# A change to a kernel

A Trainium2 kernel in raw Bass. Each change is traced through the code before it is run; then its result is given, and at the end why.

## The kernel

This version passes the check below. Lines that stand in the diff are not repeated here, as marked.

~~~python
import math
from contextlib import ExitStack
import concourse.bass as bass
from concourse import mybir
P = 128
NODES, FEAT, MUL = 3125, 128, 32
EDGES, BASIS, HID = 53125, 10, 100
CHUNKS = -(-NODES // P)
NP = CHUNKS * P
TQ = 4
# ... lines 11 to 17 stand in the diff
SLOTS_C = CHUNKS + LEAD
FLUSH_AT = (1, 4)
# ... lines 20 to 29 stand in the diff
C_DOT = C_AGG / math.sqrt(3.0)
# ... lines 31 to 37 stand in the diff
C_DUE = C_IOTA + WIN
C_COLS = C_DUE + QUADS
def edge_conv_program(nc, x, attr, node_w, consts, fc1_w, fc2_w, src_idx, dst_tiles, dst_quads,
                      edge_at, lengths, y_table, out):
    f32, i32 = mybir.dt.float32, mybir.dt.int32
    ALU = mybir.AluOpType
    ACT = mybir.ActivationFunctionType
    AX = mybir.AxisListType
    ctx = ExitStack()
    with ctx:
        def sb(name, shape, dt=f32):
            return ctx.enter_context(nc.sbuf_tensor(name, shape, dt))
        def pb(name):
            return ctx.enter_context(nc.psum_tensor(name, [P, 512], f32))
        def sem(name):
            return ctx.enter_context(nc.semaphore(name))
        out_sb = sb("out_sb", [P, SLOTS_C, FEAT])
# ... lines 55 to 69 stand in the diff
        w_sb = sb("w_sb", [P, W_COLS])
        c_sb = sb("c_sb", [P, C_COLS])
        ones = sb("ones", [P, P])
        fc1_sb = sb("fc1_sb", [BODY * BASIS, BODY, HID])
        fc2_sb = sb("fc2_sb", [HID, P])
        len_sb = sb("len_sb", [BODY * BASIS, (TURNS + 1) * QE])
        idx_sb = sb("idx_sb", [P, TILES + AHEAD * TQ], i32)
        idx_now = sb("idx_now", [P, SLOTS, TQ], i32)
        dst_sb = sb("dst_sb", [P, TILES + TQ], i32)
        dst_rel = sb("dst_rel", [P, TILES + TQ])
        ea_sb = sb("ea_sb", [P, TILES + TQ, NK])
        dq_sb = sb("dq_sb", [QUADS, QE], i32)
        q_min = sb("q_min", [QUADS, 1])
        q_max = sb("q_max", [QUADS, 1])
        q_span = sb("q_span", [QUADS, 1])
        diag = sb("diag", [QUADS, 2, QUADS])
        base_row = sb("base_row", [1, 1 + QUADS], i32)
        span_top = sb("span_top", [P, 1])
        rounds_sb = sb("rounds_sb", [P, 1], i32)
        slack = sb("slack", [P, QUADS])
        slack_min = sb("slack_min", [P, 1])
        one_round = sb("one_round", [P, 1])
# ... lines 92 to 98 stand in the diff
        blank = sb("blank", [P, 1, 1])
        stage_sb = sb("stage_sb", [P, NK, P])
        fc1_ps = [pb(f"fc1_ps{i}") for i in range(2)]
        w_ps = [pb(f"w_ps{i}") for i in range(2)]
# ... lines 103 to 108 stand in the diff
        s_const = sem("s_const")
        s_fc = sem("s_fc")
        s_idx = sem("s_idx")
        s_dst = sem("s_dst")
        s_dq = sem("s_dq")
        s_ea = sem("s_ea")
        s_len = sem("s_len")
        s_ones = sem("s_ones")
        s_zero = sem("s_zero")
        s_chain = sem("s_chain")
# ... lines 119 to 127 stand in the diff
        s_y = sem("s_y")
        s_ysb = sem("s_ysb")
        s_table = sem("s_table")
        s_self = sem("s_self")
        s_skip = sem("s_skip")
        s_wscaled = sem("s_wscaled")
        idx_staged = sem("idx_staged")
        y_free = sem("y_free")
        quads_begun = sem("quads_begun")
        gathered = [sem(f"gathered{j}") for j in range(SLOTS)]
        fc1_done = sem("fc1_done")
        silu_done = sem("silu_done")
        fc2_done = sem("fc2_done")
        sel_done = sem("sel_done")
        prod_a_done = sem("prod_a_done")
        prod_b_done = sem("prod_b_done")
        agg_done = sem("agg_done")
        summed = sem("summed")
        moved = sem("moved")
        s_blank = sem("s_blank")
        s_again = sem("s_again")
        staged = sem("staged")
        stages = sem("stages")
        cleared = sem("cleared")
        mapped = sem("mapped")
        flushed = sem("flushed")
        s_out = sem("s_out")
# ... lines 155 to 167 stand in the diff
            def load_x(i):
# ... lines 169 to 180 stand in the diff
            for g, (c, n) in enumerate(GROUPS):
                sp.wait_ge(s_ysb, g + 1)
                sp.dma_start(y_rows[:, c:c + n, :], y_sb[:, c:c + n, :]).then_inc(s_table, 16)
            sp.wait_ge(s_again, 2)
            rounds = nc.sync.value_load(rounds_sb[0:1, 0:1], min_val=1, max_val=NP)
            first = nc.sync.value_load(again[0:1, 0:1], min_val=LEAD, max_val=LEAD + LAST_FLUSHED)
            count = nc.sync.value_load(again[0:1, 1:2], min_val=CHUNKS - LAST_FLUSHED, max_val=CHUNKS)
            with nc.sync.Fori(0, rounds) as r:
                with nc.sync.Fori(0, TURNS) as b:
                    turn = r * TURNS + b
                    sp.wait_ge(flushed, turn * 2 + 3)
                    sp.wait_ge(s_out, turn * 16 + 16)
                    sp.dma_start(out_rows[:, bass.ds(b * 2, 2), :],
                                 out_sb[:, bass.ds(b * 2, 2), :]).then_inc(s_out, 16)
            stores = rounds * TURNS + 1
            with nc.sync.Fori(0, count) as k:
                sp.wait_ge(flushed, rounds * (TURNS * 2) + k + 2)
                sp.wait_ge(s_out, stores * 16 + k * 16)
                c = last_chunks(first + k)
                sp.dma_start(out_rows[:, bass.ds(c, 1), :],
                             out_sb[:, bass.ds(c, 1), :]).then_inc(s_out, 16)
            sp.wait_ge(s_out, stores * 16 + count * 16)
# ... lines 203 to 264 stand in the diff
            rounds = nc.scalar.value_load(rounds_sb[0:1, 0:1], min_val=1, max_val=NP)
            with nc.scalar.Fori(0, rounds) as r:
# ... lines 267 to 276 stand in the diff
            def link(ins):
                links[0] += 1
# ... lines 279 to 321 stand in the diff
            link(nc.vector.tensor_tensor(q_span[:, :], q_max[:, :], q_min[:, :], ALU.subtract))
            dve.wait_ge(s_const, 16)
            for a, ends in enumerate((q_min, q_span)):
# ... lines 325 to 332 stand in the diff
            nc.vector.tensor_scalar(base_row[:, 1:], win_ps[0:1, 0:QUADS], float(LEAD * P), None, ALU.add)
            nc.vector.tensor_tensor(slack[:, :], win_ps[:, 0:QUADS], c_sb[:, C_DUE:C_DUE + QUADS],
                                    ALU.subtract)
            link(nc.vector.tensor_reduce(span_top[:, :], win_ps[:, QUADS:2 * QUADS], AX.X, ALU.max))
            nc.vector.tensor_scalar(rounds_sb[:, :], span_top[:, :], 1.0 / WIN, ROUND_UP,
                                    ALU.mult, ALU.add).then_inc(s_rounds, 1)
            nc.vector.tensor_scalar(one_round[:, :], span_top[:, :], float(WIN), float(LAST_FLUSHED),
                                    ALU.is_lt, ALU.mult)
            link(nc.vector.tensor_reduce(slack_min[:, :], slack[:, :], AX.X, ALU.min))
            link(nc.vector.scalar_tensor_tensor(complete[:, :], slack_min[:, :], 0.0, one_round[:, :],
                                                ALU.is_ge, ALU.mult))
            nc.vector.tensor_scalar(again[:, 0:1], complete[:, :], float(LEAD), None,
# ... lines 345 to 350 stand in the diff
                dst_sb[:, 0:TILES].rearrange("p (q t) -> p q t", t=TQ),
                win_ps[:, 0:QUADS].unsqueeze(2).to_broadcast([P, QUADS, TQ]), ALU.subtract)
            link(nc.vector.tensor_tensor(dst_rel[:, TILES:], dst_sb[:, TILES:],
                                         win_ps[:, 0:1].to_broadcast([P, TQ]), ALU.subtract))
            link(nc.vector.tensor_scalar(dst_rel[:, TILES:], dst_rel[:, TILES:], float(WIN), None,
                                         ALU.subtract))
            dve.wait_ge(s_nw, 16)
            nc.vector.tensor_scalar(w_sb[:, W_SELF:W_AGG], w_sb[:, W_SELF:W_AGG], C_SELF, None,
                                    ALU.mult).then_inc(s_wscaled, 1)
            nc.vector.tensor_scalar(w_sb[:, W_AGG:W_DOT], w_sb[:, W_AGG:W_DOT], C_AGG, None, ALU.mult)
            for lo, hi, scale in ((0, 32, C_AGG), (32, 64, C_DOT), (64, 128, C_DOT)):
                last = nc.vector.tensor_scalar(w_sb[lo:hi, W_DOT:], w_sb[lo:hi, W_DOT:], scale, None,
                                               ALU.mult)
            last.then_inc(s_wscaled, 1)
            def build_sel(col, i):
                for t in range(TQ):
                    last = nc.vector.scalar_tensor_tensor(
                        sel[:, i, t, :, :],
                        iota.unsqueeze(1).to_broadcast([P, NK, WIN]),
                        dst_rel[:, bass.ds(col + t, 1)],
                        ea_sb[:, bass.ds(col + t, 1), :].rearrange("p o k -> p (o k)").unsqueeze(2)
                        .to_broadcast([P, NK, WIN]),
                        ALU.is_equal, ALU.mult)
                last.then_inc(sel_done, 1)
            dve.wait_ge(s_ea, 16)
            build_sel(0, 0)
            for g, (c, n) in enumerate(GROUPS):
                dve.wait_ge(s_self, g + 1)
# ... lines 379 to 390 stand in the diff
                here = agg[:, :, bass.ds(base, WIN)]
                nc.vector.tensor_tensor(
                    here, here, agg_ps[i][:, 0:NK * WIN].rearrange("p (k n) -> p k n", k=NK),
                    ALU.add).then_inc(summed, 1)
            def stage(c, n, adds):
                dve.wait_ge(mapped, n)
                dve.wait_ge(summed, adds)
                dve.sem_inc(stages, 1)
                nc.vector.tensor_copy(stage_sb[:, :, :], agg[:, :, bass.ds(c * P, P)]).then_inc(staged, 1)
                dve.wait_ge(staged, n)
                dve.sem_inc(stages, 1)
                nc.vector.tensor_copy(agg[:, :, bass.ds(c * P, P)],
                                      blank[:, :, :].to_broadcast([P, NK, P])).then_inc(cleared, 1)
                dve.wait_ge(cleared, n)
            def to_output(c, n, turn):
                dve.wait_ge(mapped, n + 1)
                dve.wait_ge(flushed, n)
                dve.wait_ge(s_out, turn * 16 + 16)
                nc.vector.scalar_tensor_tensor(
                    out_sb[:, bass.ds(c, 1), :].rearrange("p o f -> p (o f)"), flush_ps[:, 0:P],
                    attr_all[:, bass.ds(c, 1)], out_sb[:, bass.ds(c, 1), :].rearrange("p o f -> p (o f)"),
                    ALU.mult, ALU.add).then_inc(flushed, 1)
            dve.sem_inc(mapped, 1)
            dve.sem_inc(flushed, 1)
            dve.wait_ge(s_blank, 2)
            rounds = nc.vector.value_load(rounds_sb[0:1, 0:1], min_val=1, max_val=NP)
            first = nc.vector.value_load(again[0:1, 0:1], min_val=LEAD, max_val=LEAD + LAST_FLUSHED)
            count = nc.vector.value_load(again[0:1, 1:2], min_val=CHUNKS - LAST_FLUSHED, max_val=CHUNKS)
            with nc.vector.Fori(0, rounds) as r:
                with nc.vector.Fori(0, TURNS) as b:
                    turn = r * TURNS + b
                    for j in range(BODY):
                        i = j % 2
                        quad = b * BODY + j
                        step = r * QUADS + quad
# ... lines 426 to 435 stand in the diff
                            y[:, :, 0:1, :].to_broadcast([P, TQ, 2, MUL]), ALU.mult)
                        nc.vector.tensor_tensor(
                            pr[:, :, 0, 1:4, :], w[:, :, 2:3, :].to_broadcast([P, TQ, 3, MUL]),
                            y[:, :, 1:4, :], ALU.mult).then_inc(prod_a_done, 1)
                        nc.vector.tensor_tensor(
                            pr[:, :, 1, 1:4, :], w[:, :, 3:4, :].to_broadcast([P, TQ, 3, MUL]),
                            y[:, :, 1:4, :], ALU.mult).then_inc(prod_b_done, 1)
                        add_sums(base, 1 - i, step)
                        build_sel((quad + 1) * TQ, (j + 1) % 2)
                        dve.wait_ge(prod_b_done, step + 1)
                        dve.sem_inc(y_free, 1)
                        for k, at in enumerate(FLUSH_AT):
                            n = turn * 2 + k + 1
                            if j == at:
                                stage(b * 2 + k, n, step + 2)
                            if j == at + 2:
                                to_output(b * 2 + k, n, turn)
                dve.wait_ge(sel_done, (r + 1) * QUADS + 1)
                nc.vector.tensor_scalar(dst_rel[:, :], dst_rel[:, :], float(WIN), None,
                                        ALU.subtract).then_inc(moved, 1)
                nc.vector.tensor_copy(base_row[:, 0:1], base_row[:, QUADS:]).then_inc(moved, 1)
                dve.wait_ge(moved, r * 3 + 2)
                nc.vector.tensor_scalar(base_row[:, 1:], base_row[:, 1:], float(WIN), float(SLOTS_C * P - WIN),
                                        ALU.add, ALU.min).then_inc(moved, 1)
                dve.wait_ge(moved, r * 3 + 3)
            base = nc.vector.value_load(base_row[0:1, 0:1], min_val=0, max_val=SLOTS_C * P - WIN)
            add_sums(base, (QUADS - 1) % 2, rounds * QUADS)
            with nc.vector.Fori(0, count) as k:
                n = rounds * (TURNS * 2) + k + 1
                c = last_chunks(first + k)
                stage(c, n, rounds * QUADS + 2)
# ... lines 467 to 499 stand in the diff
            def fc2(i):
                for t in range(TQ):
                    last = nc.tensor.matmul(w_ps[i][:, t * P:(t + 1) * P], h_sb[:, i, t * P:(t + 1) * P],
                                            fc2_sb[:, :], start=True, stop=True)
                last.then_inc(fc2_done, 1)
            pe.wait_ge(s_fc, 32)
            pe.wait_ge(s_len, 16)
            pe.wait_ge(s_ht, ng)
            fc1(slice(0, QE), 0, 0)
            fc1(slice(0, QE), 1, 1)
            pe.wait_ge(s_ysb, ng)
# ... lines 511 to 516 stand in the diff
                ps = agg_ps[g % 2]
                for k in range(n):
                    last = nc.tensor.matmul(ps[:, k * P:(k + 1) * P], h_t[:, c + k, :],
                                            w_sb[:, W_SELF:W_SELF + P], start=True, stop=True)
                last.then_inc(s_self, 1)
            pe.wait_ge(s_skip, ng)
            def linear(n):
                pe.wait_ge(staged, n)
                pe.wait_ge(flushed, n)
                o = flush_ps[:, 0:P]
                nc.tensor.matmul(o, stage_sb[:, 0, :], w_sb[:, W_AGG:W_AGG + P], start=True, stop=False)
                for d in range(3):
                    cols = o.rearrange("p (k u) -> p k u", k=4)[:, 0:d + 2:d + 1, :]
                    wd = w_sb[:, W_DOT + 64 * d:W_DOT + 64 * (d + 1)].rearrange("p (k u) -> p k u", k=2)
                    last = nc.tensor.matmul(cols, stage_sb[:, 1 + d, :], wd, start=False, stop=(d == 2))
                last.then_inc(mapped, 1)
            pe.wait_ge(s_wscaled, 2)
            pe.wait_ge(s_again, 2)
            rounds = nc.tensor.value_load(rounds_sb[0:1, 0:1], min_val=1, max_val=NP)
            count = nc.tensor.value_load(again[0:1, 1:2], min_val=CHUNKS - LAST_FLUSHED, max_val=CHUNKS)
            with nc.tensor.Fori(0, rounds) as r:
                with nc.tensor.Fori(0, TURNS) as b:
                    for j in range(BODY):
                        i = j % 2
                        step = r * QUADS + b * BODY + j
                        pe.wait_ge(silu_done, step + 2)
                        fc2((j + 1) % 2)
                        fc1(bass.ds((b + (j + 2) // BODY) * QE, QE), (j + 2) % BODY, i)
                        pe.wait_ge(sel_done, step + 1)
                        pe.wait_ge(prod_a_done, step + 1)
                        for t in range(TQ):
                            nc.tensor.matmul(agg_ps[i][:, 0:WIN], prod[:, i, t, 0, :], sel[:, i, t, 0, :],
                                             start=(t == 0), stop=(t == TQ - 1))
                        pe.wait_ge(prod_b_done, step + 1)
                        for t in range(TQ):
                            last = nc.tensor.matmul(agg_ps[i][:, WIN:NK * WIN], prod[:, i, t, 1, :],
                                                    sel[:, i, t, 1:NK, :].rearrange("p k n -> p (k n)"),
                                                    start=(t == 0), stop=(t == TQ - 1))
                        last.then_inc(agg_done, 1)
                        for k, at in enumerate(FLUSH_AT):
                            if j == at + 1:
                                linear((r * TURNS + b) * 2 + k + 1)
            with nc.tensor.Fori(0, count) as k:
                linear(rounds * (TURNS * 2) + k + 1)
def kernel(x, src, dst, edge_attr_10, edge_attr_4, node_vec1, L0_gnn_W_sc0, L0_gnn_W_sc1,
           L0_gnn_W_l10, L0_gnn_W_l11, L0_gnn_W_l20, L0_gnn_W_l21, L0_gnn_W_fc1, L0_gnn_W_fc2):
    import numpy as np
    import concourse.bacc as bacc
    from concourse.bass_utils import run_bass_kernel_spmd
    f = np.float32
    def by_direction(a):
        v = a[:, MUL:].reshape(-1, MUL, 3).transpose(0, 2, 1).reshape(-1, 3 * MUL)
        return np.concatenate([a[:, :MUL], v], axis=1)
    def padded(a, rows):
        o = np.zeros((rows,) + a.shape[1:], a.dtype)
        o[:a.shape[0]] = a
        return o
    def blocks(w0, w1):
        o = np.zeros((FEAT, FEAT), f)
        for k, w in enumerate((w0, w1, w1, w1)):
            o[k * MUL:(k + 1) * MUL, k * MUL:(k + 1) * MUL] = w
        return o
    x, src, dst = np.asarray(x), np.asarray(src), np.asarray(dst)
    ea, lens = np.asarray(edge_attr_4), np.asarray(edge_attr_10)
    w20, w21 = np.asarray(L0_gnn_W_l20), np.asarray(L0_gnn_W_l21)
    E = QUADS * QE
    node_w = np.zeros((FEAT, W_COLS), f)
    node_w[:, W_IN:W_IN + P] = blocks(L0_gnn_W_l10, L0_gnn_W_l11)
    node_w[:, W_SELF:W_SELF + P] = blocks(L0_gnn_W_sc0, L0_gnn_W_sc1)
    node_w[:, W_AGG:W_AGG + P] = blocks(w20[:MUL], w21[MUL:])
    for d in range(3):
        c = W_DOT + 64 * d
        node_w[MUL * (d + 1):MUL * (d + 2), c:c + MUL] = w20[MUL:]
        node_w[:MUL, c + MUL:c + 2 * MUL] = w21[:MUL]
    consts = np.zeros((P, C_COLS), f)
    consts[:, C_IDENT:C_IDENT + P] = np.eye(P, dtype=f)
    consts[:, C_IOTA:C_IOTA + WIN] = np.arange(WIN, dtype=f)
    for turn in range(TURNS):
        for k, at in enumerate(FLUSH_AT):
            consts[:, C_DUE + turn * BODY + at:] = max(0, (turn * 2 + k + 1 - LEAD) * P)
    fc1_w = np.zeros((BODY, BASIS, BODY, HID), f)
    for j in range(BODY):
        fc1_w[j, :, j] = L0_gnn_W_fc1
    def tiles(a, extra):
        t = a.reshape((TILES, P) + a.shape[1:])
        t = t.transpose((1, 0) + tuple(range(2, t.ndim)))
        return np.concatenate([t, t[:, :extra]], axis=1)
    src_p = padded(src, E)
    dst_p = np.concatenate([dst, np.repeat(dst[-1:], E - EDGES)])
# ... lines 606 to 612 stand in the diff
        "fc1_w": fc1_w.reshape(BODY * BASIS, BODY, HID),
        "fc2_w": np.asarray(L0_gnn_W_fc2),
        "src_idx": tiles(src_p, AHEAD * TQ),
        "dst_tiles": tiles(dst_p, TQ),
        "dst_quads": dst_p.reshape(QUADS, QE),
        "edge_at": tiles(padded(ea, E), TQ),
        "lengths": np.concatenate([len_p, len_p[:, :QE]], axis=1),
    }
    arrays = {f"{k}_dram": np.ascontiguousarray(a) for k, a in arrays.items()}
    nc = bacc.Bacc("TRN2", target_bir_lowering=False, num_devices=1)
    args = [nc.dram_tensor(k, a.shape, mybir.dt.from_np(a.dtype), kind="ExternalInput").ap()
            for k, a in arrays.items()]
    y_table = nc.dram_tensor("y_table", (NP, FEAT), mybir.dt.float32, kind="Internal").ap()
    out = nc.dram_tensor("out_dram", (SLOTS_C * P, FEAT), mybir.dt.float32, kind="ExternalOutput").ap()
    edge_conv_program(nc, *args, y_table, out)
    o = run_bass_kernel_spmd(nc, [arrays], core_ids=[0]).results[0]["out_dram"][LEAD * P:LEAD * P + NODES]
    v = o[:, MUL:].reshape(NODES, 3, MUL).transpose(0, 2, 1).reshape(NODES, 3 * MUL)
    return np.concatenate([o[:, :MUL], v], axis=1)
~~~

## The check

Each version is built for the chip and then run in the instruction-level simulator with its race detector on. The run must end, and the outputs must be finite and agree with the reference within bounds. A version can fail by a data race, a semaphore race, a deadlock, NaN or inf, wrong values, a read of memory that it has not written, or a refusal by the build. The simulator fills memory that was never written with NaN and refuses most reads of bytes that still belong to an earlier tile.

## Change 1, to the kernel above

~~~diff
--- before.py
+++ after.py
@@ -11,7 +11,8 @@
 QE = TQ * P
 QUADS = -(-EDGES // QE)
 BODY = 8
-SLOTS = 4
+SLOTS = 8
+EARLY = 4
 TURNS = QUADS // BODY
 TILES = QUADS * TQ
 LEAD = 3
@@ -20,10 +21,13 @@
 LAST_FLUSHED = 2 * TURNS - LEAD
 WIN = 42
 NK = 4
-AHEAD = 2
+AHEAD = 7
+AGG_CUTS = (0, 20, 46, 96)
 LN_EPS = 1e-5
+STD_AT = 4
+WARM = 12
 ROUND_UP = 0.51
-assert QUADS % BODY == 0 and BODY % SLOTS == 0 and SLOTS % 2 == 0
+assert QUADS % BODY == 0 and SLOTS == BODY and EARLY < AHEAD < SLOTS
 C_SELF = math.sin(math.pi / 8) / math.sqrt(MUL)
 C_AGG = (math.cos(math.pi / 8) / math.sqrt(2 * MUL) / math.sqrt(16.0)
          / math.sqrt(HID) / math.sqrt(MUL))
@@ -31,7 +35,10 @@
 C_FC1 = 1.0 / math.sqrt(BASIS)
 BATCHES = [(0, 4), (4, 8), (12, 8), (20, 5)]
 GROUPS = [(c, min(4, CHUNKS - c)) for c in range(0, CHUNKS, 4)]
-BATCH_OF = [next(i for i, (b, m) in enumerate(BATCHES) if b <= c < b + m) for c, _ in GROUPS]
+COLS = CHUNKS + EARLY * TQ
+COL_BATCHES = BATCHES + [(CHUNKS + q * TQ, TQ) for q in range(EARLY)]
+COL_GROUPS = GROUPS + [(CHUNKS + q * TQ, TQ) for q in range(EARLY)]
+BATCH_OF = [next(i for i, (b, m) in enumerate(COL_BATCHES) if b <= c < b + m) for c, _ in COL_GROUPS]
 W_IN, W_SELF, W_AGG, W_DOT = 0, 128, 256, 384
 W_COLS = W_DOT + 3 * 64
 C_IDENT, C_IOTA = 0, 128
@@ -55,15 +62,15 @@
         x_sb = out_sb[:, LEAD:, :]
         attr_all = sb("attr_all", [P, SLOTS_C])
         attr_sb = attr_all[:, LEAD:]
-        stats = sb("stats", [P, CHUNKS, 6])
-        m_sum = sb("m_sum", [P, CHUNKS])
-        m_diff = sb("m_diff", [P, CHUNKS])
-        v_sum = sb("v_sum", [P, CHUNKS])
-        m_sq = sb("m_sq", [P, CHUNKS])
-        shift = sb("shift", [P, CHUNKS])
-        var = sb("var", [P, CHUNKS])
-        std = sb("std", [P, CHUNKS])
-        rstd = sb("rstd", [P, CHUNKS])
+        stats = sb("stats", [P, COLS, 6])
+        m_neg = sb("m_neg", [P, COLS])
+        m_diff = sb("m_diff", [P, COLS])
+        v_sum = sb("v_sum", [P, COLS])
+        m_sq = sb("m_sq", [P, COLS])
+        var = sb("var", [P, COLS])
+        std = sb("std", [P, COLS])
+        rstd = sb("rstd", [P, COLS])
+        y_scale = sb("y_scale", [P, COLS])
         xn = sb("xn", [P, CHUNKS, FEAT])
         h_t = sb("h_t", [P, CHUNKS, P])
         y_sb = xn
@@ -92,7 +99,7 @@
         complete = sb("complete", [P, 1])
         again = sb("again", [P, 2], i32)
         h_sb = sb("h_sb", [HID, 2, QE])
-        y_src = sb("y_src", [P, SLOTS, TQ, FEAT])
+        y_src = sb("y_src", [P, SLOTS, TQ, FEAT + 1])
         prod = sb("prod", [P, 2, TQ, 2, FEAT])
         sel = sb("sel", [P, 2, TQ, NK, WIN])
         agg = sb("agg", [P, NK, SLOTS_C * P])
@@ -103,6 +110,7 @@
         agg_ps = [pb(f"agg_ps{i}") for i in range(2)]
         win_ps = pb("win_ps")
         flush_ps = pb("flush_ps")
+        y_ps = w_ps + agg_ps
         s_x = [sem(f"s_x{i}") for i in range(len(BATCHES))]
         s_attr = sem("s_attr")
         s_nw = sem("s_nw")
@@ -119,9 +127,10 @@
         s_diag = sem("s_diag")
         s_win = sem("s_win")
         s_rounds = sem("s_rounds")
+        s_mean = sem("s_mean")
         s_var = sem("s_var")
         s_std = sem("s_std")
-        s_rstd = sem("s_rstd")
+        s_warm = sem("s_warm")
         s_xn = sem("s_xn")
         s_xt = sem("s_xt")
         s_ht = sem("s_ht")
@@ -155,13 +164,25 @@
         all_stored = sem("all_stored")
         ident = c_sb[:, C_IDENT:C_IDENT + P]
         iota = c_sb[:, C_IOTA:C_IOTA + WIN]
-        x_rows = x.rearrange("(c p) f -> p c f", p=P)
+        x_rows = x[:, 0:FEAT].rearrange("(c p) f -> p c f", p=P)
+        y_early = y_src[:, 0:EARLY, :, :].rearrange("p q t f -> p (q t) f")
+        def columns(chunks, c, n):
+            if c < CHUNKS:
+                return chunks[:, c:c + n, :]
+            return y_early[:, c - CHUNKS:c - CHUNKS + n, 0:FEAT]
         y_rows = y_table.rearrange("(c p) f -> p c f", p=P)
         out_rows = out.rearrange("(c p) f -> p c f", p=P)
         def last_chunks(c):
             return nc.s_assert_within(
                 c, LEAD, SLOTS_C - 1,
                 skip_runtime_bounds_check_because="first + count is SLOTS_C, as both come from one flag")
+        def clear_agg(engine, part):
+            cuts = [c * P // 4 for c in AGG_CUTS] + [SLOTS_C * P]
+            where = agg[:, :, cuts[part]:cuts[part + 1]]
+            if part < 2:
+                engine.memset(where, 0.0).then_inc(s_zero, 1)
+            else:
+                engine.memzero(where).then_inc(s_zero, 1)
         block = ctx.enter_context(nc.Block())
         @block.sync
         def _(sp):
@@ -169,12 +190,11 @@
                 c, n = BATCHES[i]
                 sp.dma_start(x_sb[:, c:c + n, :], x_rows[:, c:c + n, :]).then_inc(s_x[i], 16)
             sp.sem_inc(s_out, 16)
+            sp.dma_start(idx_sb[:, :], src_idx).then_inc(s_idx, 16)
             load_x(0)
             load_x(1)
-            sp.dma_start(c_sb[:, :], consts).then_inc(s_const, 16)
             load_x(2)
             load_x(3)
-            sp.dma_start(dq_sb[:, :], dst_quads).then_inc(s_dq, 16)
             sp.dma_start(fc1_sb[:, :, :], fc1_w).then_inc(s_fc, 16)
             sp.dma_start(ea_sb[:, :, :], edge_at).then_inc(s_ea, 16)
             sp.dma_start(len_sb[:, :], lengths).then_inc(s_len, 16)
@@ -203,62 +223,77 @@
             sp.sem_inc(all_stored, 1)
         @block.gpsimd
         def _(pool):
-            nc.gpsimd.memset(ones[:, :], 1.0).then_inc(s_ones, 1)
             nc.gpsimd.memset(blank[:, :, :], 0.0).then_inc(s_blank, 1)
+            clear_agg(nc.gpsimd, 0)
+            pool.wait_ge(s_idx, 16)
+            for q in range(EARLY):
+                for t in range(TQ):
+                    pool.indirect_dma_start(
+                        y_src[:, q, t, :], None, x[:, :],
+                        bass.IndirectOffsetOnAxis(idx_sb[:, q * TQ + t:q * TQ + t + 1], 0),
+                    ).then_inc(gathered[q], 16)
             nc.gpsimd.memset(out_sb[:, 0:LEAD, :], 0.0).then_inc(s_blank, 1)
-            nc.gpsimd.memset(agg[:, :, :], 0.0).then_inc(s_zero, 1)
+            def gather(j, step):
+                pool.wait_ge(idx_staged, step + 1)
+                pool.wait_ge(y_free, step + 1)
+                pool.sem_inc(quads_begun, 1)
+                slot = (j + EARLY) % SLOTS
+                for t in range(TQ):
+                    pool.indirect_dma_start(
+                        y_src[:, slot, t, 0:FEAT], None, y_table[:, :],
+                        bass.IndirectOffsetOnAxis(idx_now[:, slot, t:t + 1], 0),
+                    ).then_inc(gathered[slot], 16)
             pool.wait_ge(s_rounds, 1)
             rounds = nc.gpsimd.value_load(rounds_sb[0:1, 0:1], min_val=1, max_val=NP)
             pool.wait_ge(s_table, 16 * len(GROUPS))
-            with nc.gpsimd.Fori(0, rounds) as r:
-                with nc.gpsimd.Fori(0, TURNS) as b:
-                    for j in range(BODY):
-                        step = r * QUADS + b * BODY + j
-                        pool.wait_ge(idx_staged, step + 1)
-                        pool.wait_ge(y_free, step + 1)
-                        pool.sem_inc(quads_begun, 1)
-                        for t in range(TQ):
-                            pool.indirect_dma_start(
-                                y_src[:, j % SLOTS, t, :], None, y_table[:, :],
-                                bass.IndirectOffsetOnAxis(idx_now[:, j % SLOTS, t:t + 1], 0),
-                            ).then_inc(gathered[j % SLOTS], 16)
+            with nc.gpsimd.Fori(1, rounds * TURNS) as b:
+                for j in range(BODY):
+                    gather(j, b * BODY + j)
+            for j in range(BODY - EARLY):
+                gather(j, rounds * QUADS + j)
         @block.scalar
         def _(act):
+            act.dma_start(c_sb[:, :], consts).then_inc(s_const, 16)
             act.dma_start(w_sb[:, :], node_w).then_inc(s_nw, 16)
+            act.dma_start(dq_sb[:, :], dst_quads).then_inc(s_dq, 16)
             act.dma_start(attr_all[:, :], attr).then_inc(s_attr, 16)
             act.dma_start(fc2_sb[:, :], fc2_w).then_inc(s_fc, 16)
-            act.dma_start(idx_sb[:, :], src_idx).then_inc(s_idx, 16)
             act.dma_start(dst_sb[:, :], dst_tiles).then_inc(s_dst, 16)
-            def deviations(i):
-                c, n = BATCHES[i]
-                act.wait_ge(s_var, i + 1)
+            nc.scalar.preload_act_table(ACT.Sqrt)
+            clear_agg(nc.scalar, 2)
+            def centre(g):
+                c, n = COL_GROUPS[g]
+                act.wait_ge(s_mean, BATCH_OF[g] + 1)
+                for k in range(c, c + n):
+                    nc.scalar.activation(columns(xn, k, 1), columns(x_sb, k, 1), ACT.Identity,
+                                         bias=m_neg[:, k:k + 1], scale=2.0).then_inc(s_xn, 1)
+            def relu(g):
+                c, n = COL_GROUPS[g]
+                act.wait_ge(s_xt, g + 1)
+                nc.scalar.activation(columns(h_t, c, n),
+                                     fc1_ps[g % 2][:, 0:n * P].rearrange("p (n f) -> p n f", f=P),
+                                     ACT.Relu).then_inc(s_ht, 1)
+            def deviations(c, n, count):
+                act.wait_ge(s_var, count)
                 nc.scalar.activation(std[:, c:c + n], var[:, c:c + n], ACT.Sqrt).then_inc(s_std, 1)
-            def normalise(g):
-                c, n = GROUPS[g]
-                act.wait_ge(s_rstd, BATCH_OF[g] + 1)
-                for k in range(c, c + n):
-                    nc.scalar.activation(xn[:, k, :], x_sb[:, k, :], ACT.Identity, bias=shift[:, k:k + 1],
-                                         scale=rstd[:, k:k + 1]).then_inc(s_xn, 1)
-            def relu(g):
-                c, n = GROUPS[g]
-                act.wait_ge(s_xt, g + 1)
-                nc.scalar.activation(h_t[:, c:c + n, :], fc1_ps[g % 2][:, 0:n * P],
-                                     ACT.Relu).then_inc(s_ht, 1)
-            for g in range(len(GROUPS) + 2):
-                if g < len(GROUPS):
-                    if g == 0 or BATCH_OF[g] != BATCH_OF[g - 1]:
-                        deviations(BATCH_OF[g])
-                    normalise(g)
-                if g >= 2:
-                    relu(g - 2)
+            for g in range(len(COL_GROUPS) + 1):
+                if g < len(COL_GROUPS):
+                    centre(g)
+                if g == STD_AT:
+                    deviations(0, CHUNKS, 1)
+                if g >= 1:
+                    relu(g - 1)
+            deviations(CHUNKS, EARLY * TQ, 2)
             def stage(q_col, slot):
                 nc.scalar.copy(idx_now[:, slot, :], idx_sb[:, q_col]).then_inc(idx_staged, 1)
             def silu(i):
                 nc.scalar.activation(h_sb[:, i, :], fc1_ps[i][0:HID, :], ACT.Silu,
                                      scale=C_FC1).then_inc(silu_done, 1)
             act.wait_ge(s_idx, 16)
-            for q in range(AHEAD):
+            act.sem_inc(idx_staged, BODY)
+            for q in range(EARLY, AHEAD):
                 stage(slice(q * TQ, (q + 1) * TQ), q)
+            clear_agg(nc.scalar, 3)
             act.wait_ge(fc1_done, 1)
             silu(0)
             act.wait_ge(s_rounds, 1)
@@ -267,10 +302,10 @@
                 with nc.scalar.Fori(0, TURNS) as b:
                     for j in range(BODY):
                         step = r * QUADS + b * BODY + j
-                        act.wait_ge(y_free, step + AHEAD + 1)
-                        stage(bass.ds((b * BODY + j + AHEAD) * TQ, TQ), (j + AHEAD) % SLOTS)
                         act.wait_ge(fc1_done, step + 2)
                         silu((j + 1) % 2)
+                        act.wait_ge(y_free, step + BODY + AHEAD + 1 - EARLY)
+                        stage(bass.ds((b * BODY + j + AHEAD) * TQ, TQ), (j + AHEAD) % SLOTS)
         @block.vector
         def _(dve):
             links = [0]
@@ -279,43 +314,49 @@
                 ins.then_inc(s_chain, 1)
                 dve.wait_ge(s_chain, links[0])
             def statistics(i):
-                c, n = BATCHES[i]
+                c, n = COL_BATCHES[i]
+                if c < CHUNKS:
+                    dve.wait_ge(s_x[i], 16)
+                else:
+                    dve.wait_ge(gathered[(c - CHUNKS) // TQ], 16 * TQ)
+                for k in range(c, c + n):
+                    last = nc.vector.bn_stats(stats[:, k, :], columns(x_sb, k, 1).rearrange("p o f -> p (o f)"))
+                link(last)
+                nc.vector.scalar_tensor_tensor(m_neg[:, c:c + n], stats[:, c:c + n, 1], -1.0,
+                                               stats[:, c:c + n, 4], ALU.mult,
+                                               ALU.subtract).then_inc(s_mean, 1)
+            def variances(c, n):
                 cs = slice(c, c + n)
-                dve.wait_ge(s_x[i], 16)
-                for k in range(c, c + n):
-                    last = nc.vector.bn_stats(stats[:, k, :], x_sb[:, k, :])
-                link(last)
                 m0, v0, m1, v1 = (stats[:, cs, k] for k in (1, 2, 4, 5))
-                nc.vector.tensor_tensor(m_sum[:, cs], m0, m1, ALU.add)
-                nc.vector.tensor_tensor(m_diff[:, cs], m0, m1, ALU.subtract)
-                link(nc.vector.tensor_tensor(v_sum[:, cs], v0, v1, ALU.add))
+                nc.vector.tensor_tensor(v_sum[:, cs], v0, v1, ALU.add)
+                link(nc.vector.tensor_tensor(m_diff[:, cs], m0, m1, ALU.subtract))
                 nc.vector.tensor_scalar(v_sum[:, cs], v_sum[:, cs], 1.0 / FEAT, LN_EPS, ALU.mult, ALU.add)
                 link(nc.vector.scalar_tensor_tensor(m_sq[:, cs], m_diff[:, cs], 0.25, m_diff[:, cs],
                                                     ALU.mult, ALU.mult))
                 nc.vector.tensor_tensor(var[:, cs], m_sq[:, cs], v_sum[:, cs], ALU.add).then_inc(s_var, 1)
-            def scales(i):
-                c, n = BATCHES[i]
+            def scales(c, n, attr_of, count):
                 cs = slice(c, c + n)
-                dve.wait_ge(s_std, i + 1)
+                dve.wait_ge(s_std, count)
                 link(nc.vector.reciprocal(rstd[:, cs], std[:, cs]))
-                nc.vector.scalar_tensor_tensor(shift[:, cs], m_sum[:, cs], -0.5, rstd[:, cs],
-                                               ALU.mult, ALU.mult).then_inc(s_rstd, 1)
+                link(nc.vector.scalar_tensor_tensor(y_scale[:, cs], rstd[:, cs], 0.5, attr_of,
+                                                    ALU.mult, ALU.mult))
             def table(g):
-                c, n = GROUPS[g]
+                c, n = COL_GROUPS[g]
                 dve.wait_ge(s_y, g + 1)
                 nc.vector.tensor_tensor(
-                    y_sb[:, c:c + n, :], w_ps[g % 2][:, 0:n * P].rearrange("p (c f) -> p c f", f=FEAT),
-                    attr_sb[:, c:c + n].unsqueeze(2).to_broadcast([P, n, FEAT]), ALU.mult).then_inc(s_ysb, 1)
-            dve.sem_inc(y_free, SLOTS)
+                    columns(y_sb, c, n), y_ps[g % 4][:, 0:n * P].rearrange("p (c f) -> p c f", f=FEAT),
+                    y_scale[:, c:c + n].unsqueeze(2).to_broadcast([P, n, FEAT]), ALU.mult).then_inc(s_ysb, 1)
+            nc.vector.memset(ones[:, :], 1.0).then_inc(s_ones, 1)
+            clear_agg(nc.vector, 1)
+            dve.sem_inc(y_free, BODY + SLOTS - EARLY)
             dve.sem_inc(summed, 1)
-            statistics(0)
-            scales(0)
-            statistics(1)
-            scales(1)
-            statistics(2)
-            scales(2)
-            statistics(3)
-            scales(3)
+            nb, ng = len(BATCHES), len(GROUPS)
+            for i in range(nb):
+                statistics(i)
+            variances(0, CHUNKS)
+            dve.wait_ge(s_attr, 16)
+            scales(0, CHUNKS, attr_sb, 1)
+            table(0)
             dve.wait_ge(s_dq, 16)
             nc.vector.tensor_reduce(q_min[:, :], dq_sb[:, :], AX.X, ALU.min)
             link(nc.vector.tensor_reduce(q_max[:, :], dq_sb[:, :], AX.X, ALU.max))
@@ -325,8 +366,12 @@
                 last = nc.vector.tensor_scalar(diag[:, a, :], ident[0:QUADS, 0:QUADS], ends[:, 0:1], None,
                                                ALU.mult)
             last.then_inc(s_diag, 1)
-            dve.wait_ge(s_attr, 16)
-            for g in range(len(GROUPS)):
+            table(1)
+            statistics(nb)
+            table(2)
+            table(3)
+            statistics(nb + 1)
+            for g in range(4, ng):
                 table(g)
             dve.wait_ge(s_win, 1)
             nc.vector.memset(base_row[:, 0:1], 0)
@@ -345,6 +390,12 @@
                                     ALU.add).then_inc(s_again, 1)
             nc.vector.tensor_scalar(again[:, 1:2], complete[:, :], -1.0, float(CHUNKS), ALU.mult,
                                     ALU.add).then_inc(s_again, 1)
+            for q in range(2, EARLY):
+                statistics(nb + q)
+            variances(CHUNKS, EARLY * TQ)
+            scales(CHUNKS, EARLY * TQ, y_early[:, :, FEAT], 2)
+            for q in range(EARLY):
+                table(ng + q)
             dve.wait_ge(s_dst, 16)
             nc.vector.tensor_tensor(
                 dst_rel[:, 0:TILES].rearrange("p (q t) -> p q t", t=TQ),
@@ -379,12 +430,13 @@
                 ps = agg_ps[g % 2]
                 for k in range(n):
                     last = nc.vector.scalar_tensor_tensor(
-                        x_sb[:, c + k, :], ps[:, k * P:(k + 1) * P], attr_sb[:, c + k:c + k + 1],
+                        x_sb[:, c + k, :], ps[:, k * P:(k + 1) * P], y_scale[:, c + k:c + k + 1],
                         x_sb[:, c + k, :], ALU.mult, ALU.add)
                 last.then_inc(s_skip, 1)
             dve.wait_ge(s_skip, len(GROUPS))
             nc.vector.memset(agg_ps[1][:, 0:NK * WIN], 0.0).then_inc(agg_done, 1)
-            dve.wait_ge(s_zero, 1)
+            dve.wait_ge(s_zero, 4)
+            dve.wait_ge(s_ysb, ng + EARLY)
             def add_sums(base, i, step):
                 dve.wait_ge(agg_done, step + 1)
                 dve.wait_ge(summed, step + 1)
@@ -426,10 +478,9 @@
                         base = nc.vector.value_load(base_row[0:1, bass.ds(quad, 1)],
                                                     min_val=0, max_val=SLOTS_C * P - WIN)
                         dve.wait_ge(fc2_done, step + 1)
-                        use = turn * (BODY // SLOTS) + j // SLOTS + 1
-                        dve.wait_ge(gathered[j % SLOTS], use * (16 * TQ))
+                        dve.wait_ge(gathered[j], turn * (16 * TQ) + 16 * TQ)
                         w = w_ps[i][:, :].rearrange("p (t k u) -> p t k u", t=TQ, k=4)
-                        y = y_src[:, j % SLOTS, :, :].rearrange("p t (k u) -> p t k u", k=4)
+                        y = y_src[:, j, :, 0:FEAT].rearrange("p t (k u) -> p t k u", k=4)
                         pr = prod[:, i, :, :, :].rearrange("p t a (k u) -> p t a k u", k=4)
                         nc.vector.tensor_tensor(
                             pr[:, :, :, 0, :], w[:, :, 0:2, :],
@@ -467,33 +518,40 @@
                 to_output(c, n, rounds * TURNS)
         @block.tensor
         def _(pe):
+            pe.wait_ge(s_ones, 1)
+            for _ in range(WARM):
+                last = nc.tensor.matmul(win_ps[:, 0:P], ones[:, :], ones[:, :], start=True, stop=True)
+            last.then_inc(s_warm, 1)
             pe.wait_ge(s_const, 16)
             pe.wait_ge(s_nw, 16)
-            ng = len(GROUPS)
+            ng = len(COL_GROUPS)
             for g in range(ng + 1):
                 if g < ng:
-                    c, n = GROUPS[g]
+                    c, n = COL_GROUPS[g]
                     if g >= 2:
                         pe.wait_ge(s_ht, g - 1)
                     for k in range(n):
                         pe.wait_ge(s_xn, c + k + 1)
-                        last = nc.tensor.transpose(fc1_ps[g % 2][:, k * P:(k + 1) * P], xn[:, c + k, :],
+                        last = nc.tensor.transpose(fc1_ps[g % 2][:, k * P:(k + 1) * P],
+                                                   columns(xn, c + k, 1).rearrange("p o f -> p (o f)"),
                                                    ident)
                     last.then_inc(s_xt, 1)
                 if g:
-                    c, n = GROUPS[g - 1]
+                    c, n = COL_GROUPS[g - 1]
                     pe.wait_ge(s_ht, g)
-                    if g >= 3:
-                        pe.wait_ge(s_ysb, g - 2)
+                    if g >= 5:
+                        pe.wait_ge(s_ysb, g - 4)
                     for k in range(n):
-                        last = nc.tensor.matmul(w_ps[(g - 1) % 2][:, k * P:(k + 1) * P], h_t[:, c + k, :],
+                        last = nc.tensor.matmul(y_ps[(g - 1) % 4][:, k * P:(k + 1) * P],
+                                                columns(h_t, c + k, 1).rearrange("p o f -> p (o f)"),
                                                 w_sb[:, W_IN:W_IN + P], start=True, stop=True)
                     last.then_inc(s_y, 1)
-            pe.wait_ge(s_ones, 1)
-            pe.wait_ge(s_diag, 1)
-            nc.tensor.matmul(win_ps[:, 0:2 * QUADS], ones[0:QUADS, :],
-                             diag[:, :, :].rearrange("q a n -> q (a n)"),
-                             start=True, stop=True).then_inc(s_win, 1)
+                if g == len(GROUPS):
+                    pe.wait_ge(s_diag, 1)
+                    pe.wait_ge(s_warm, 1)
+                    nc.tensor.matmul(win_ps[:, 0:2 * QUADS], ones[0:QUADS, :],
+                                     diag[:, :, :].rearrange("q a n -> q (a n)"),
+                                     start=True, stop=True).then_inc(s_win, 1)
             def fc1(col, group, i):
                 nc.tensor.matmul(fc1_ps[i][0:HID, :], fc1_sb[:, group, :], len_sb[:, col],
                                  start=True, stop=True).then_inc(fc1_done, 1)
@@ -511,6 +569,7 @@
             pe.wait_ge(silu_done, 1)
             fc2(0)
             pe.wait_ge(s_wscaled, 1)
+            ng = len(GROUPS)
             for g, (c, n) in enumerate(GROUPS):
                 if g >= 2:
                     pe.wait_ge(s_skip, g - 1)
@@ -606,7 +665,7 @@
     len_p = padded(lens, E).reshape(TURNS, BODY, QE, BASIS).transpose(1, 3, 0, 2).reshape(
         BODY * BASIS, TURNS * QE)
     arrays = {
-        "x": by_direction(padded(x, NP)),
+        "x": np.concatenate([by_direction(padded(x, NP)), padded(np.asarray(node_vec1), NP)], axis=1),
         "attr": np.concatenate([np.zeros((LEAD, P), f), padded(np.asarray(node_vec1), NP).reshape(CHUNKS, P)]).T,
         "node_w": node_w,
         "consts": consts,
~~~

### Trace

1. The diff, in order.
 - Constants: SLOTS 4→8, EARLY=4, AHEAD 2→7; COLS=41, COL_GROUPS=7+4 groups, COL_BATCHES=4+4.
 - Buffers: statistics widen to 41 columns; `m_neg` and `y_scale` replace `m_sum` and `shift`; y_src rows become 129 wide; `y_ps = w_ps + agg_ps`; `s_mean` and `s_warm` are added.
 - Helpers: `x_rows` is sliced to 128 columns; `columns` and `clear_agg` are new.
 - sync: the idx load moves here; consts and dst_quads move to scalar.
 - gpsimd: early gathers from x, a shifted gather loop and a tail.
 - scalar: centre, relu, deviations, staging of quads 4 to 6, and silu before stage.
 - vector: mean first, scales later, early tables, `s_zero` 4, new `gathered` counts.
 - tensor: warm-up matmuls, 11 groups, four y banks, win matmul inside the loop.
 - host: x gains node_vec1 as column 128.

2. Sizes. QUADS=104, TURNS=13, TILES=416, SLOTS_C=28. y_src is 8·4·129·4 = 16512 bytes against 8192. The largest others are agg 57344, len_sb 28672, out_sb 14336, and xn and h_t 12800 each; all tensors sum to about 188 kB, against the 208 KiB the Trainium skill's SBUF page gives as usable. PSUM stays at 8 banks, since y_ps only renames four.

3. Arithmetic. m_neg = −m0−m1 = −2·mean, and centre computes 2x−2·mean. Relu commutes with a positive factor, so 0.5·rstd may come after the matmul; `y_scale` is 0.5·rstd·attr. The table uses it, and so does the self term through `y_scale[:, c + k:c + k + 1]`, which also needs attr. Values agree with the old form. For early columns attr comes from `y_early[:, :, FEAT]`, gathered by the same source index; in-place writes touch only 0:FEAT, so column 128 survives to `scales`.

4. Is early y_src safe through four reuses? The gather finishes at `gathered[q]` 64, which vector awaits before bn_stats. centre overwrites in place after s_mean, which follows bn_stats. Transposes wait s_xn (25+1 onward, since the counter runs over all 41 columns). relu overwrites after s_xt, the matmul follows s_ht, and table overwrites after s_y. Each overwrite follows its readers' completion.

5. Startup cycles between scalar, tensor and vector. Vector gives s_mean 1..4 and s_var 1 needing only x loads. Scalar reaches g=4 with relu(0..2) done, then `deviations(0, CHUNKS, 1)`. Tensor first asks for s_ysb at g=5 (value 1), which table(0) supplies after s_std. At g=7 it needs centre(7), hence s_mean 5, given after table(1); then s_ysb 3 and s_diag, both already reachable. Vector's table(6) needs s_y 7, issued in that same iteration, and scalar's relu(6) comes before centre(8). So s_win arrives. centre(9) needs s_mean 7, after s_win; g=11 needs s_ysb 7. Last, s_var 2, s_std 2, tables 7 to 10. No cycle.

6. PSUM banks. The matmul of group g−1 at g=5 writes y_ps[0]; s_ysb 1 means its previous reader, table(0), is done. At g=11 it writes y_ps[2], last used by group 6; s_ysb 7 covers that. fc1_ps alternates under `s_ht, g - 1`. After the loop `ng` is still 11, so s_ht 11 precedes fc1, and s_ysb 11 precedes fc2 and the self matmuls in agg_ps; `ng = len(GROUPS)` comes only after these two waits, making s_skip wait 7. Warm-up writes win_ps after s_ones; the win matmul starts afresh on the same queue after s_warm. Vector reads win_ps only after s_win.

7. Does the gather numbering line up? Step 8 uses slot 4, so step = quad+4. The b loop from 1 covers steps 8..rounds·104−1; the tail adds rounds·104..+3, quads 100..103 in slots 4..7. idx_staged starts at 8, quad 4 makes it 9, and step 8 waits for 9. The counts match. Scalar's last staged column is (96+7+7)·4 = 440, ending at 444, exactly idx_sb's width.

8. Slot reuse. y_free starts at 8+8−4=12. Step 12 (quad 8, slot 0) waits for 13, so step 0 has been consumed. Scalar at step s waits s+12, hence s consumed steps; it writes slot (s+7)%8, last holding quad s−1, whose gather vector had awaited. At s=0 it passes at once and fills slot 7 for the first time. Last step of one round: 103 waits 115 = 12+103, reachable.

9. Could `gathered[j]` be met by wrong increments? The wait is 64·turn+64, and the next gather into that slot starts only after that use. The Trainium skill's DMA page warns that partial completions of DMAs sharing a semaphore can fill a count; here the full total of the four is awaited. s_table is likewise awaited at 112.

10. Main-loop progress. silu at step s follows stage at s−1, needing vector step s−2. Vector step s needs fc2 from tensor step s−1, hence scalar step s−1, hence vector step s−3 at most. Quad s was staged at step s−7. No cycle.

11. Clearing agg. Cuts 0, 640, 1472, 3072, 3584 tile the free range across pool, vector and scalar twice; `dve.wait_ge(s_zero, 4)` needs all four. blank and out_sb still give s_blank 2. idx_sb is awaited by pool and scalar separately.

12. New operands. The size-one merge `"p o f -> p (o f)"` over a 129-step row, `memzero` and `preload_act_table` on scalar are builder matters; the pattern itself is a plain 128-element run. node_vec1 must have two axes for the concatenation; `setup_inputs` is not printed, so that shape stays unverified. Gathers of 129 columns match x's width.

13. Weighing. The riskiest new access is the early y_src chain with in-place writes; s_mean, s_xt, s_y and `dve.wait_ge(s_ysb, ng + EARLY)` close it. Residual doubt lies only in builder calls and a host shape. The forecast is a pass.

Verdict before the run: it passes the check (chance of passing: 84 in 100).

### Result

The version passed the check.

## Why change 1 passed

A near version deadlocked:

~~~text
DeadlockException: Deadlock detected!
simulate(): machine quiescent with 37 timeline(s) still parked — deadlock:
  core 0 I-1870: parked on SemWait { wait: SyncWait { sync_type: semaphore, id: 123, ant_name: Some("s_xn"), wait_mode: sem_ge_imm, wait_value: Some(34), wait_reg: None }, receive_overhead_ns: 29 }
  core 0 I-250: parked on SemWait { wait: SyncWait { sync_type: semaphore, id: 118, ant_name: Some("s_rounds"), wait_mode: sem_ge_imm, wait_value: Some(1), wait_reg: None }, receive_overhead_ns: 8 }
[cut]
~~~

From that version to this one:

~~~diff
--- before.py
+++ after.py
@@ -547,9 +547,10 @@
                                                 w_sb[:, W_IN:W_IN + P], start=True, stop=True)
                     last.then_inc(s_y, 1)
-            pe.wait_ge(s_diag, 1)
-            pe.wait_ge(s_warm, 1)
-            nc.tensor.matmul(win_ps[:, 0:2 * QUADS], ones[0:QUADS, :],
-                             diag[:, :, :].rearrange("q a n -> q (a n)"),
-                             start=True, stop=True).then_inc(s_win, 1)
+                if g == len(GROUPS):
+                    pe.wait_ge(s_diag, 1)
+                    pe.wait_ge(s_warm, 1)
+                    nc.tensor.matmul(win_ps[:, 0:2 * QUADS], ones[0:QUADS, :],
+                                     diag[:, :, :].rearrange("q a n -> q (a n)"),
+                                     start=True, stop=True).then_inc(s_win, 1)
             def fc1(col, group, i):
                 nc.tensor.matmul(fc1_ps[i][0:HID, :], fc1_sb[:, group, :], len_sb[:, col],
~~~

The easiest place to break is the window matmul, which sits inside a ring of three engines. The vector queue holds `dve.wait_ge(s_win, 1)` ahead of `for q in range(2, EARLY): statistics(nb + q)`. The last two early batches therefore get their means only after `s_win`. In group 9, tensor waits for column 33 with `pe.wait_ge(s_xn, c + k + 1)`, value 34. That column is batch 6, so scalar's `centre` first needs `s_mean` 7, which comes from `statistics(nb + 2)`.

The near version issued the matmul that raises `s_win` after the whole group loop. Tensor parked on `s_xn` at 34, exactly the first column of group 9, and gpsimd parked on `s_rounds`, which vector gives only after `s_win`. The vector and scalar waits are cut from the message, so those two links come from the code.

`if g == len(GROUPS):` issues the matmul at g=7, before groups 8 and 9. What it waits for needs no later group: `s_diag` comes before `table(1)`, and `s_warm` comes from the warm-up. Group 6's `s_y` 7, which vector's `table(6)` needs, is issued earlier in the same trip, so vector passes `table(6)` and can take `s_win`. The rule, from the code, is that a queue must not wait for something that depends on its own later instruction.

On a chip. No chip run of this version is shown, and a pass in the simulator leaves that open.

The trace in hindsight. The forecast was right. Step 5 decided it: it places `s_win` at g=7 and notes "centre(9) needs s_mean 7, after s_win", which is the edge on which the near version deadlocked. It did not say that leaving the matmul after the loop would close the ring. One detail of step 8 is false, without harm: at scalar steps 1 to 4 of the first round, `idx_now` slots 0 to 3 are filled for the first time and held no earlier quad, since quads 0 to 3 are gathered from `idx_sb`. The result settles step 12's open points for this check: the build accepted the builder calls and the merged views, and the concatenation with `node_vec1` worked, although `setup_inputs` is not printed. The tensors that step 2 sums also fitted.

To carry over. When a prologue loop gains trips whose inputs another engine produces only after a later result, check that the instruction giving that result is issued inside the loop, before the first such trip.
